# Normalised three-tap convolution, multi-head attention, projection and routed LoRA dense layer

A Trainium2 kernel in raw Bass, and a series of changes to it. Each change is traced through the code, then its result is given.

Sync, Pool, ACT, DVE and PE each run one instruction stream, and explicit semaphore counts order them. For each of 16 row tiles, DVE takes statistics, Pool raises the variance to a power, ACT or DVE scales `xn` in place, PE transposes the tile into PSUM, and ACT copies the result to `xT`. PE also runs 24 `first_unit` products, which ACT copies through four `stage` slots for Sync to store in `m_dram`. Meanwhile DVE builds `u` over the bytes of `xn`, and ACT builds `x_hi` over those of `xT`. The 24 main convolution steps follow, then attention by group and a final normalised, routed dense layer.

## The inputs

The reference program's inputs, by name, type and shape:

~~~text
L0_attn_inputs: float32 [2, 1024, 1024]
L0_attn_conv_w: float32 [3, 1024, 768]
L0_attn_conv_b: float32 [768]
L0_attn_wq: float32 [256, 16, 64]
L0_attn_bq: float32 [16, 64]
L0_attn_wk: float32 [256, 16, 64]
L0_attn_bk: float32 [16, 64]
L0_attn_wv: float32 [256, 16, 64]
L0_attn_bv: float32 [16, 64]
L0_attn_wo: float32 [16, 64, 256]
L0_attn_bo: float32 [256]
L0_attn_proj_w: float32 [256, 1024]
L0_attn_proj_b: float32 [1024]
L0_ffn_W_base: float32 [1024, 1024]
L0_ffn_b_base: float32 [1024]
L0_ffn_lora_A: float32 [16, 8, 1024]
L0_ffn_lora_B: float32 [16, 1024, 8]
L0_ffn_router_W: float32 [16, 1024]
L0_ffn_router_b: float32 [16]
L0_ffn_domain_prior: float32 [16]
L0_ffn_active: int32 [4]
~~~

## The kernel

This version passes the check below. Parts that the changes do not touch are left out, as marked.

~~~python
import math
from contextlib import ExitStack
import concourse.bass as bass
from concourse import mybir
F32 = mybir.dt.float32
F32R = mybir.dt.float32r
I32 = mybir.dt.int32
ALU = mybir.AluOpType
ACT = mybir.ActivationFunctionType
AX_X = mybir.AxisListType.X
P = 128
N, L, DM = 2, 1024, 1024
W, H, DH = 256, 16, 64
TOK = N * L
DC = DM // P
MC = 3 * W // P
WC = W // P
LT = L // P
QUADS = L // 4
QT = N * QUADS
NV = 4
EPS = 1e-5
HW_ = H * DH
GB = 2
GT = GB * P
BANK = 512
E_TOT, E_ACT, RANK = 16, 4, 8
ER = E_ACT * RANK
PRIOR_EPS = 1e-12
LORA_SCALE = 16.0 / 8.0
MASKED = -1e30
def wait(eng, sem, count):
    if isinstance(count, int) and count <= 0:
        return
    eng.wait_ge(sem, count)
class Space:
    def __init__(self, nc, ctx, prefix):
        self.nc, self.ctx, self.prefix = nc, ctx, prefix
    def sb(self, name, shape, dtype=F32):
        return self.ctx.enter_context(self.nc.sbuf_tensor(f"{self.prefix}_{name}", shape, dtype))
    def ps(self, name, shape):
        return self.ctx.enter_context(self.nc.psum_tensor(f"{self.prefix}_{name}", shape, F32))
    def sem(self, name):
        return self.ctx.enter_context(self.nc.semaphore(f"{self.prefix}_{name}"))
def three_pass(pe, out, w_hi, w_lo, x_hi, x_lo, first, last):
    pe.matmul(out, w_hi, x_hi, start=first, stop=False)
    pe.matmul(out, w_hi, x_lo, start=False, stop=False)
    return pe.matmul(out, w_lo, x_hi, start=False, stop=last)
def size_of(shape):
    return -(-4 * math.prod(shape[1:]) // 32) * 32
def place(nc, offset, tensors):
    out = []
    for name, shape, dtype in tensors:
        out.append(nc.alloc_sbuf_tensor_at(name, shape, dtype, offset=offset))
        offset += size_of(shape)
    return out
def stepped(t, offset, *dims):
    whole = t[:]
    return bass.AP(whole.tensor, whole.offset + offset, [whole.ap[0], *dims])
def network(nc, ident, x, conv_w, conv_b, wq, wk, wv, wo, pw, bq, bk, bv, bo, pb, w_base, b_base, lora_a, lora_b, router_w, router_b,
            prior, active, c_dram, m_dram, x1, out):
    DUOS = MC // 2
    NP4 = DC // 2
    NA = N * DUOS * NP4
    NK = MC * NP4
    AW, RR, WR, ST = 4, 3, 2, 4
    DVE_SCALES = (2, 5, LT - 1)
    ROW = 4 * (QUADS + 1) - 1
    P0, P1, P2, P3 = 0, QUADS + 1, 2 * (QUADS + 1), 3 * (QUADS + 1)
    O0, O1, O2, O3 = 0, 1, 2, 3
    C_A, C_B = -1.0 / 6.0, 1.0 / 12.0
    EARLY = 5
    TURN_AT = {3: (0, 1), 4: (2, 3), 5: (4, 5), 6: (6, 7)}
    LAST = MC - 1
    def act_scaled(n, j):
        return LT + j + 1 - len(DVE_SCALES) if n else sum(i not in DVE_SCALES for i in range(j + 1))
    NG = TOK // GT
    NP = H // 2
    NJ = NP * NG
    UN = 2 * GB
    OC = HW_ // P
    VT = GB * HW_ // BANK
    YT = GB * DM // BANK
    SC, NRM, TR, PV, OT, AO = 2, 3, 4, 5, 5, 6
    HEAD = 3
    def v_unit(g, i):
        n = i - 3
        return n if g < NG and 0 <= n < VT else None
    def y_unit(g, i):
        e, n = (g - 1, 0) if i == NP - 1 else (g - 2, i + 1)
        return (e, n) if 0 <= e < NG and n < YT else None
    def vcols(n):
        return n % 2, slice(n // 2 * BANK, (n // 2 + 1) * BANK)
    def ycols(n):
        return n // 2, slice(n % 2 * BANK, (n % 2 + 1) * BANK)
    TT = TOK // P
    Z = ER + E_ACT
    WZ = Z + DM
    NB = 3
    COLS = ((0, 354), (354, 708), (708, WZ))
    OFF = (Z, 0, 0)
    OUT = tuple((lo + off - Z, hi - Z) for (lo, hi), off in zip(COLS, OFF))
    KB = 3 * ER + 2
    XS = 4
    with ExitStack() as ctx:
        sp = Space(nc, ctx, "net")
        CHUNK = size_of([P, NV, QT])
        base = nc.sbuf_base
        XH = base
        XL = XH + size_of([P, DC * N * ROW])
        RAW = XL + DC * CHUNK
        WEIGHTS = RAW + size_of([P, RR, 2, 5, P])
        MZ = WEIGHTS + 2 * size_of([P, WR, 2, NV, P])
        SH = MZ + size_of([P, 2, QT])
        WQK = size_of([P, 2, WC, HW_])
        CY = SH + 2 * WQK
        sp.sb("arena", [P, (CY - base + 2 * size_of([P, MC, GT])) // 4])
        bqk_c, bv_c, bcb_c, mhalf = sp.sb("bqk_c", [P, 2, OC]), sp.sb("bv_c", [P, OC]), sp.sb("bcb_c", [P, WC + MC]), sp.sb("mhalf", [P, 1])
        bo_c, cb_c = bcb_c[:, 0:WC], bcb_c[:, WC:WC + MC]
        xT, = place(nc, XH, (("xT", [P, DC * N * ROW], F32),))
        x_hi, = place(nc, XH, (("x_hi", [P, DC, NV, QT], F32R),))
        xn, = place(nc, XL, (("xn", [P, N, LT, DM], F32),))
        u, = place(nc, XL, (("u", [P, DC, NV, QT], F32),))
        x_lo, = place(nc, XL, (("x_lo", [P, DC, NV, QT], F32R),))
        raw, w_hi, w_lo, scratch = place(nc, RAW, (("raw", [P, RR, 5, 2, P], F32), ("w_hi", [P, WR, NV, 2, P], F32R),
                                                   ("w_lo", [P, WR, NV, 2, P], F32R), ("scratch", [P, 2, QT], F32)))
        cyz, = place(nc, RAW, (("cyz", [P, TOK // P, 4, P // 4], F32),))
        maz, = place(nc, MZ, (("maz", [P, 2, QT], F32),))
        wa, = place(nc, WEIGHTS, (("wa", [P, AW, 2, 2, 2, P], F32),))
        ua, = place(nc, SH, (("ua", [P, DC, 2, QT], F32),))
        stage, cstats, cmv, cvareps, crstd, cshift = place(nc, CY, (
            ("stage", [P, ST, 2, QUADS], F32), ("cstats", [P, 2, 6], F32), ("cmv", [P, N, LT, 2], F32), ("cvareps", [P, N, LT], F32),
            ("crstd", [P, N, LT], F32), ("cshift", [P, N, LT], F32)))
        cya, maa = place(nc, CY, (("cya", [P, TOK // P, 4, P // 4], F32), ("maa", [P, 2, QT], F32)))
        cy = [cya] * LAST + [cyz]
        ma = [maa] * LAST + [maz]
        wqk_hi, wqk_lo, c_raw, c0_hi = place(nc, SH, (("wqk_hi", [P, 2, WC, HW_], F32R), ("wqk_lo", [P, 2, WC, HW_], F32R),
                                                      ("c_raw", [P, MC, GT], F32), ("c0_hi", [P, MC, GT], F32R)))
        wqk_raw, = place(nc, SH + WQK, (("wqk_raw", [P, 2, WC, HW_], F32),))
        c_lo, qf, kf = place(nc, XH, (("c_lo", [P, 2, MC, GT], F32R), ("qf", [P, 2, GT], F32), ("kf", [P, 2, GT], F32)))
        pr, pT, mask, negmax, rsum, rrec, ba_c, a_raw, r_raw, act_sb, lbias, logp, lsum, stats, mv, vareps, rstd, logit, fnegmax, expl, esum, erec, alpha, az = \
            place(nc, XL, (
                ("pr", [P, 4, UN, P], F32), ("pT", [P, 2, GB, 2 * P], F32), ("mask", [P, P], F32), ("negmax", [P, 2, UN], F32),
# ... lines 144 to 182 left out
        yp = (tuple(psum[:, b] for b in (1, 2, 4)), tuple(psum[:, b] for b in (5, 6, 3)))
        x_loaded = [[sp.sem(f"x_loaded{n}_{j}") for j in range(LT)] for n in range(N)]
        wa_loaded = [sp.sem(f"wa_loaded{i}") for i in range(AW)]
        raw_loaded = [sp.sem(f"raw_loaded{i}") for i in range(RR)]
# ... lines 187 to 206 left out
        def turned(n, j):
            i = 2 * (j % 4) if n == 0 else 2 * (j % 2)
            return psum[:, i:i + 2]
        def duo_acc(d, mi):
            return psum[:, 4 + 2 * (d % 2) + mi]
        def pair(c, n, first, second):
            row = (N * c + n) * ROW
            return stepped(xT, row + first, (second - first, 2), (1, QUADS))
        def both(c, first, second):
            return stepped(xT, N * c * ROW + first, (second - first, 2), (ROW, N), (1, QUADS))
        def by_plane(t):
            return t.rearrange("p (b i k) -> p b k i", k=4, i=32)
        def planes_of(t):
            return t.rearrange("p (b k i) -> p b k i", k=4, i=32)
        def is_step(jj):
            return 0 <= jj < NJ
        @block.sync
        def _(sync):
            def load_x(n, j):
                sync.dma_start(xn[:, n, j], x[n, j * P:(j + 1) * P, :]).then_inc(x_loaded[n][j], 16)
            def load_wa(a):
                q, p = a // NP4 % DUOS, a % NP4
                wait(sync, s["a_done"], a - AW + 1)
                sync.dma_start(wa[:, a % AW], conv_w[2 * q:2 * q + 2, p, :, 1:3].rearrange("m p t c f -> p m t c f")).then_inc(wa_loaded[a % AW], 16)
            def store_m(d, mi):
                i, n, q = 2 * d + mi, d // DUOS, d % DUOS
                sync.wait_ge(s["a_evac"], i + 1)
                sync.dma_start(m_dram[2 * q + mi, :, :, n * QUADS:(n + 1) * QUADS], stage[:, i % ST]).then_inc(a_stored[i % ST], 16)
            def load_raw(k):
                m, p = k // NP4, k % NP4
                wait(sync, s["w_lo_ready"], k - RR + 1)
                sync.dma_start(raw[:, k % RR, 0:3], conv_w[m, p]).then_inc(raw_loaded[k % RR], 16)
            def load_m(m):
                sync.dma_start(ma[m][:], m_dram[m]).then_inc(s["ma_loaded"], 16)
            def store_c(m):
                sync.wait_ge(s["cy_ready"], m + 1)
                sync.dma_start(c_dram[m], cy[m][:].rearrange("p n k i -> p (n k i)")).then_inc(s["c_stored"], 16)
            def load_c(g):
                sync.dma_start(c_raw[:], c_dram[:, :, GT * g:GT * (g + 1)].rearrange("m p l -> p m l")).then_inc(s["c_loaded"], 16)
            def first_slot(a):
                if a + AW < NA:
                    load_wa(a + AW)
                if a % NP4 == 0 and a:
                    store_m(a // NP4 - 1, 0)
                    store_m(a // NP4 - 1, 1)
                if a >= NA - RR - 4 and a < NA - 4:
                    load_raw(a - (NA - RR - 4))
# ... lines 254 to 282 left out
            def x_rows(t, g):
                return t[GT * g:GT * (g + 1), :].rearrange("(k p) d -> p k d", p=P)
            def load_tile(t):
                sync.wait_ge(s["x1_stored"], 16 * (t // GB + 1))
                sync.dma_start(x1t[t % XS][:], x1[t * P:(t + 1) * P]).then_inc(f_loaded[t % XS], 16)
            def attention_step(g, i):
# ... lines 289 to 327 left out
                if (g, i) == (9, 0):
                    sync.wait_ge(s["b_split_lo"], 1)
                    sync.wait_ge(s["sc_done"], NJ)
                    for part, r0, r1, at in ((b_hi, 0, ER, 0), (b_hi, 0, ER, ER), (b_lo, 0, ER, 2 * ER),
                                             (b_hi, ER, ER + 1, 3 * ER), (b_lo, ER, ER + 1, 3 * ER + 1)):
                        sync.dma_start(b_stack[at:at + r1 - r0, :].bitcast(F32), part[r0:r1, :].bitcast(F32)).then_inc(s["b_stacked"], 16)
            for j in range(LT):
                load_x(0, j)
            for a in range(AW):
                load_wa(a)
            for j in range(LT):
                load_x(1, j)
            sync.dma_start(cb_c[:], conv_b).then_inc(s["bias_loaded"], 16)
# ... lines 341 to 354 left out
        def _(pool):
            def power(n, j):
                pool.wait_ge(s["var_ready"], LT * n + j + 1)
                pool.tensor_tensor(crstd[:, n, j:j + 1], cvareps[:, n, j:j + 1], mhalf[:], ALU.pow).then_inc(s["rstd_ready"], 1)
            def mix(k):
                r = raw[:, k % RR]
                pool.wait_ge(s["pre_ready"], k + 1)
                pool.tensor_tensor(r[:, 2:5:2], r[:, 1:4:2], r[:, 2:5:2], ALU.add).then_inc(s["ef_ready"], 1)
            def c_low(g, h):
                m = slice(3 * h, 3 * h + 3)
                pool.wait_ge(s["c_hi_ready"], 2 * (g - 1) + h + 1)
                wait(pool, s["qk_done"], NP * (g - 1))
                wait(pool, s["v_done"], VT * (g - 1))
                pool.tensor_tensor(c_lo[:, g % 2, m], c_raw[:, m], c_hi[g % 2][:, m], ALU.subtract).then_inc(s["c_lo_ready"], 1)
            def tile_power(t):
                pool.wait_ge(s["fvar_ready"], t + 1)
                pool.tensor_tensor(rstd[:, t % 2], vareps[:, t % 2], mhalf[:], ALU.pow).then_inc(s["frstd_ready"], 1)
# ... lines 372 to 389 left out
            for n in range(N):
                for j in range(LT):
                    power(n, j)
            for k in range(NK):
# ... lines 394 to 403 left out
            def store(t):
                pool.wait_ge(s["y_ready"], NB * (t + 1))
                pool.dma_start(out[t * P:(t + 1) * P], y[:, t % 2]).then_inc(y_stored[t % 2], 16)
# ... lines 407 to 413 left out
        def _(act):
            def scale(n, j):
                act.wait_ge(s["shift_ready"], act_scaled(n, j))
                act.activation(xn[:, n, j], xn[:, n, j], ACT.Identity, bias=cshift[:, n, j:j + 1], scale=crstd[:, n, j:j + 1]).then_inc(s["xn_act"], 1)
            def tile_out(n, j):
                act.wait_ge(s["transposed"], LT * n + j + 1)
                planes = stepped(xT, n * ROW + 32 * j, (N * ROW, DC), (QUADS + 1, 4), (1, 32))
                act.activation(planes, turned(n, j).rearrange("p b (c t k) -> p (b c) k t", k=4, t=32), ACT.Copy).then_inc(s["xT_ready"], 1)
            def first_out(d):
                act.wait_ge(s["a_done"], NP4 * (d + 1))
                for mi in range(2):
                    i = 2 * d + mi
                    wait(act, a_stored[i % ST], 16 * (i // ST))
                    act.activation(stage[:, i % ST].rearrange("p v i -> p (v i)"), duo_acc(d, mi), ACT.Copy).then_inc(s["a_evac"], 1)
            def high_input(c):
                act.wait_ge(s["u_ready"], c + 1)
                act.activation(x_hi[:, c], u[:, c], ACT.Copy).then_inc(s["x_hi_ready"], 1)
            def pre_scale(k):
                r = raw[:, k % RR]
                act.wait_ge(raw_loaded[k % RR], 16 * (k // RR + 1))
                act.activation(r[:, 3], r[:, 1], ACT.Copy, scale=0.5)
                act.activation(r[:, 4], r[:, 2], ACT.Copy, scale=2.0).then_inc(s["pre_ready"], 1)
            def high_weight(k):
                act.wait_ge(s["mix_ready"], k + 1)
                if k < WR:
                    act.wait_ge(s["a_done"], NA - AW + k + 1)
                else:
                    act.wait_ge(s["unit_done"], k - WR + 1)
                act.activation(w_hi[:, k % WR], raw[:, k % RR, 1:5], ACT.Copy).then_inc(s["w_hi_ready"], 1)
            def evacuate(m):
# ... lines 444 to 449 left out
                if m == LAST:
                    act.wait_ge(s["w_lo_ready"], NK)
                else:
                    wait(act, s["c_stored"], 16 * m)
                a = acc[m % 2]
# ... lines 455 to 457 left out
            def conv_slot(k):
                if k + 1 < NK:
                    high_weight(k + 1)
                if k == 0:
                    high_input(DC - 1)
                if k % NP4 == 0 and k:
                    evacuate(k // NP4 - 1)
# ... lines 465 to 474 left out
            def last_c():
                act.wait_ge(s["head_ready"], 1)
                act.activation(c0_hi[:, LAST], cyz[:, 0:GB].rearrange("p b k i -> p (b k i)"), ACT.Copy).then_inc(s["c5_hi_ready"], 1)
            def attention_step(g, i):
                J = NP * g + i
# ... lines 480 to 498 left out
                    act.wait_ge(s["qk_done"], J + 1)
                    wait(act, s["sc_done"], J - 1)
                    act.activation(qf[:, J % 2], qkp[:, 0], ACT.Identity, bias=bqk_c[:, 0, i:i + 1])
                    act.activation(kf[:, J % 2], qkp[:, 1], ACT.Identity, bias=bqk_c[:, 1, i:i + 1]).then_inc(s["qk_ready"], 1)
                if g + 1 < NG and i in (3, 4):
                    m = slice(3 * (i - 3), 3 * (i - 3) + 3)
                    act.wait_ge(s["c_loaded"], 16 * (g + 1))
                    act.activation(c_hi[(g + 1) % 2][:, m], c_raw[:, m], ACT.Copy).then_inc(s["c_hi_ready"], 1)
                n = v_unit(g, i)
                if n is not None:
                    k, cols = vcols(n)
                    act.wait_ge(s["v_done"], VT * g + n + 1)
                    act.activation(vf[:, k, cols], vy[n % 2], ACT.Copy).then_inc(s["v_ready"], 1)
                if i == 5 and 0 <= g - 1 < NG:
                    act.wait_ge(s["a_step"], NP * g)
                    wait(act, s["yy_done"], YT * (g - 1))
                    for d in range(WC):
                        a = act.activation(by_plane(a_hi[:, d]), planes_of(ap_[:, d]), ACT.Identity, bias=ba_c[:, d:d + 1])
                    a.then_inc(s["a_hi_ready"], 1)
                if (g, i) == (0, 4):
                    act.wait_ge(s["wo_loaded"], 16)
                    for k in range(2):
                        act.activation(wo_hi[:, 4 * k:4 * k + 4], wo_raw[:, 4 * k:4 * k + 4], ACT.Copy).then_inc(s["wo_hi_ready"], 1)
                if (g, i) in ((1, 1), (1, 2)):
                    act.wait_ge(s["pw_loaded"], 16)
                    act.activation(pw_hi[:, i - 1], pw_raw[:, i - 1], ACT.Copy).then_inc(s["pw_hi_ready"], 1)
            def high_values():
                act.wait_ge(s["wv_loaded"], 16)
                for k in range(WC):
                    act.activation(wv_hi[:, k], wv_raw[:, k], ACT.Copy).then_inc(s["wv_hi_ready"], 1)
            def high_dense(c):
                act.wait_ge(s["qk_done"], NJ)
                act.wait_ge(s["fw_loaded"], 16 * DC)
                act.activation(fw_hi[:, c, Z:WZ], fw_raw[:, c, Z:WZ], ACT.Copy).then_inc(s["fw_hi_ready"], 1)
            def tile_xT(t):
                for h in range(2):
                    act.wait_ge(s["fturned"], 2 * t + h + 1)
                    if h == 0:
                        wait(act, s["y_done"], NB * (t - 1))
                    act.activation(xT_hi[:, t % 2, 4 * h:4 * h + 4].rearrange("p c t -> p (c t)"), tp[h], ACT.Copy).then_inc(s["xT_hi_ready"], 1)
            def drain_step(J):
                if J == NJ:
                    high_dense(0)
                if J == NJ + 1:
                    high_dense(1)
                if J == NJ + 2:
                    act.wait_ge(s["az_loaded"], 32 * E_ACT)
                    act.activation(fw_hi[:, :, 0:ER], a_raw[:], ACT.Copy)
                    act.activation(fw_hi[:, :, ER:Z], r_raw[:].rearrange("p e c -> p c e"), ACT.Copy).then_inc(s["az_split_hi"], 1)
                    high_dense(2)
                    high_dense(3)
                if J == NJ + 3:
                    high_dense(4)
                    tile_xT(0)
                if J == NJ + 4:
                    high_dense(5)
                    high_dense(6)
                    high_dense(7)
                if J == NJ + 5:
                    act.wait_ge(s["logp_in"], 1)
                    act.activation(logp[:], lbias[:, 1], ACT.Ln).then_inc(s["logp_ready"], 1)
                if J == NJ + 6:
                    act.wait_ge(s["b_loaded"], 16 * (E_ACT + 1))
                    act.activation(b_hi[:], b_raw[:], ACT.Copy).then_inc(s["b_split_hi"], 1)
            for j in range(LT):
                if j not in DVE_SCALES:
                    scale(0, j)
                if j:
                    tile_out(0, j - 1)
            tile_out(0, LT - 1)
            for j in range(3):
                scale(1, j)
            tile_out(1, 0)
            tile_out(1, 1)
            for j in range(3, 5):
                scale(1, j)
            first_out(0)
            tile_out(1, 2)
            tile_out(1, 3)
            for j in range(5, LT):
                scale(1, j)
            for j in range(4, LT):
                tile_out(1, j)
            first_out(1)
            first_out(2)
            for c in range(3):
                high_input(c)
            first_out(3)
            for c in range(3, 5):
                high_input(c)
            pre_scale(0)
            pre_scale(1)
            first_out(4)
            high_input(5)
            high_weight(0)
            high_input(6)
            first_out(5)
            for k in range(NK):
                conv_slot(k)
            evacuate(LAST)
            attention_step(0, 0)
            attention_step(0, 1)
            last_c()
            attention_step(0, 2)
            for J in range(HEAD, NJ):
                attention_step(J // NP, J % NP)
            for J in range(NJ, NJ + NP):
                attention_step(J // NP, J % NP)
                drain_step(J)
            for t in range(TT):
                act.wait_ge(s["fmax_ready"], t + 1)
                act.activation(expl[:], logit[:], ACT.Exp, bias=fnegmax[:], accum_out=esum[:]).then_inc(s["fexp_ready"], 1)
                act.wait_ge(s["azT_done"], t + 1)
                wait(act, s["y_done"], NB * (t - 1))
                act.activation(azsT[:, t % 2], yp[1 - t % 2][0][0:KB, 0:P], ACT.Copy).then_inc(s["azsT_ready"], 1)
                if t + 1 < TT:
                    tile_xT(t + 1)
        @block.vector
        def _(dve):
            def statistics(n, j):
                k = LT * n + j
                dve.wait_ge(x_loaded[n][j], 16)
                wait(dve, s["mv_done"], k)
                dve.bn_stats(cstats[:, 0], xn[:, n, j, 0:DM // 2])
                dve.bn_stats(cstats[:, 1], xn[:, n, j, DM // 2:DM]).then_inc(s["stats_done"], 1)
                dve.wait_ge(s["stats_done"], k + 1)
                dve.bn_aggr(cmv[:, n, j], cstats[:]).then_inc(s["mv_done"], 1)
                dve.wait_ge(s["mv_done"], k + 1)
                dve.tensor_scalar(cvareps[:, n, j:j + 1], cmv[:, n, j, 1:2], EPS, None, ALU.add).then_inc(s["var_ready"], 1)
            def finish(n, j):
                dve.wait_ge(s["rstd_ready"], LT * n + j + 1)
                if n == 0 and j in DVE_SCALES:
                    dve.tensor_scalar(xn[:, n, j], xn[:, n, j], cmv[:, n, j, 0:1], crstd[:, n, j:j + 1], ALU.subtract, ALU.mult).then_inc(s["xn_dve"], 1)
                else:
                    dve.scalar_tensor_tensor(cshift[:, n, j:j + 1], cmv[:, n, j, 0:1], -1.0, crstd[:, n, j:j + 1], ALU.mult, ALU.mult).then_inc(s["shift_ready"], 1)
            def first_inputs(n, c):
                cols = slice(n * QUADS, (n + 1) * QUADS)
                for i in range(c, c + 2):
                    dve.scalar_tensor_tensor(ua[:, i, :, cols], pair(i, n, P2, P1), -5.0, pair(i, n, P0 + 1, P3), ALU.mult, ALU.add).then_inc(s["ua_part"], 1)
                for i in range(c, c + 2):
                    dve.wait_ge(s["ua_part"], DC * n + i + 1)
                    dve.scalar_tensor_tensor(ua[:, i, :, cols], pair(i, n, P0, P3 - 1), 4.0, ua[:, i, :, cols], ALU.mult, ALU.add).then_inc(s["ua_ready"], 1)
            def inputs_of(n, c, step):
                cols = slice(n * QUADS, (n + 1) * QUADS)
                half = slice(c % 2 * QUADS, (c % 2 + 1) * QUADS)
                dve.scalar_tensor_tensor(scratch[:, :, half], pair(c, n, P0, P1), -4.0, pair(c, n, P2, P3), ALU.mult, ALU.add)
                dve.tensor_tensor(u[:, c, 0:2, cols], pair(c, n, P2, P3), pair(c, n, P0, P1), ALU.subtract).then_inc(s["pair_ready"], 1)
                dve.wait_ge(s["pair_ready"], 2 * step - 1)
                dve.scalar_tensor_tensor(u[:, c, 2, cols], u[:, c, 0, cols], 2.0, u[:, c, 1, cols], ALU.mult, ALU.add)
                dve.scalar_tensor_tensor(u[:, c, 3, cols], u[:, c, 0, cols], -2.0, u[:, c, 1, cols], ALU.mult, ALU.add).then_inc(s["pair_ready"], 1)
                dve.wait_ge(s["pair_ready"], 2 * step)
                dve.tensor_tensor(u[:, c, 0, cols], scratch[:, 1, half], scratch[:, 0, half], ALU.add)
                return dve.tensor_tensor(u[:, c, 1, cols], scratch[:, 1, half], scratch[:, 0, half], ALU.subtract)
            def inputs(c):
                step = EARLY + c + 1
                if c < EARLY:
                    inputs_of(1, c, step).then_inc(s["u_ready"], 1)
                    return
                wait(dve, s["u_ready"], c)
                for n in range(N):
                    cols = slice(n * QUADS, (n + 1) * QUADS)
                    dve.scalar_tensor_tensor(scratch[:, :, cols], pair(c, n, P0, P1), -4.0, pair(c, n, P2, P3), ALU.mult, ALU.add)
                dve.tensor_tensor(u[:, c, 0:2].rearrange("p v (n i) -> p v n i", n=N), both(c, P2, P3), both(c, P0, P1), ALU.subtract).then_inc(s["pair_ready"], 1)
                dve.wait_ge(s["pair_ready"], 2 * step - 1)
# ... lines 663 to 667 left out
            def low_input(c):
                dve.wait_ge(s["x_hi_ready"], c + 1)
                dve.tensor_tensor(x_lo[:, c], u[:, c], x_hi[:, c], ALU.subtract).then_inc(s["x_lo_ready"], 1)
            def mix(k):
                r = raw[:, k % RR]
                tap = r[:, 0:1].to_broadcast([P, 2, 2, P])
                dve.wait_ge(s["ef_ready"], k + 1)
                dve.tensor_tensor(r[:, 1:4:2], r[:, 2:5:2], tap, ALU.add)
                dve.tensor_tensor(r[:, 2:5:2], r[:, 2:5:2], tap, ALU.subtract).then_inc(s["mix_ready"], 1)
            def low_weight(k):
                dve.wait_ge(s["w_hi_ready"], k + 1)
                if k < WR:
                    dve.wait_ge(s["a_done"], NA - WR + k + 1)
                dve.tensor_tensor(w_lo[:, k % WR], raw[:, k % RR, 1:5], w_hi[:, k % WR], ALU.subtract).then_inc(s["w_lo_ready"], 1)
# ... lines 682 to 699 left out
            def ends(m, lo, hi):
                o = cy[m][:, lo:hi]
                m5, m0 = (ma[m][:, v].rearrange("p (b i) -> p b i", i=32)[:, lo:hi] for v in range(2))
                dve.tensor_tensor(o[:, :, O0], o[:, :, O0], m0, ALU.add)
                return dve.scalar_tensor_tensor(o[:, :, O3], o[:, :, O3], 8.0, m5, ALU.mult, ALU.add)
# ... lines 705 to 722 left out
            def attention_step(g, i):
                J = NP * g + i
# ... lines 725 to 766 left out
            def tile_statistics(t):
                par = t % 2
                dve.wait_ge(f_loaded[t % XS], 16 * (t // XS + 1))
                wait(dve, s["fmv_done"], t - 1)
                dve.bn_stats(stats[:, par, 0], x1t[t % XS][:, 0:DM // 2])
                dve.bn_stats(stats[:, par, 1], x1t[t % XS][:, DM // 2:DM]).then_inc(s["fstats_done"], 1)
            def variance(t):
                par = t % 2
                dve.wait_ge(s["fstats_done"], t + 1)
                dve.bn_aggr(mv[:, par], stats[:, par]).then_inc(s["fmv_done"], 1)
                dve.wait_ge(s["fmv_done"], t + 1)
                dve.tensor_scalar(vareps[:, par], mv[:, par, 1:2], EPS, None, ALU.add).then_inc(s["fvar_ready"], 1)
            def tile_scale(t):
                par = t % 2
                dve.wait_ge(s["frstd_ready"], t + 1)
                wait(dve, s["fturned"], 2 * (t - 1))
                if t == 1:
                    dve.wait_ge(s["pT_done"], NJ)
                dve.tensor_scalar(fxn[par][:], x1t[t % XS][:], mv[:, par, 0:1], rstd[:, par], ALU.subtract, ALU.mult).then_inc(s["fxn_ready"], 1)
            def low_xT(t):
                for h in range(2):
                    dve.wait_ge(s["xT_hi_ready"], 2 * t + h + 1)
                    dve.tensor_tensor(xT_lo[:, t % 2, 4 * h:4 * h + 4].rearrange("p c t -> p (c t)"), tp[h],
                                      xT_hi[:, t % 2, 4 * h:4 * h + 4].rearrange("p c t -> p (c t)"), ALU.subtract).then_inc(s["xT_lo_ready"], 1)
# ... lines 791 to 802 left out
                dve.wait_ge(s["rec_ready"], t + 1)
                dve.tensor_scalar(alpha[:], expl[:], erec[:], LORA_SCALE, ALU.mult, ALU.mult).then_inc(s["alpha_ready"], 1)
                dve.wait_ge(s["alpha_ready"], t + 1)
                dve.tensor_tensor(az[:].rearrange("p (e r) -> p e r", r=RANK), zp[:, 0:ER].rearrange("p (e r) -> p e r", r=RANK),
                                  alpha[:].unsqueeze(2).to_broadcast([P, E_ACT, RANK]), ALU.mult).then_inc(s["az_ready"], 1)
                dve.wait_ge(s["az_ready"], t + 1)
                wait(dve, s["azT_done"], t - 1)
                dve.tensor_copy(azs[:, par, 0:ER], az[:]).then_inc(s["azs_hi_ready"], 1)
                dve.tensor_copy(azs[:, par, 2 * ER:3 * ER], az[:])
                dve.wait_ge(s["azs_hi_ready"], t + 1)
                dve.tensor_tensor(azs[:, par, ER:2 * ER], az[:], azs[:, par, 0:ER], ALU.subtract).then_inc(s["azs_ready"], 1)
            def tile_outputs(t, b):
                dve.wait_ge(s["y_done"], NB * t + b + 1)
                if b == 0:
                    wait(dve, y_stored[t % 2], 16 * (t // 2))
                lo, hi = OUT[b]
                dve.tensor_tensor(y[:, t % 2, lo:hi], yp[t % 2][b][:, OFF[b]:OFF[b] + hi - lo], x1t[t % XS][:, lo:hi], ALU.add).then_inc(s["y_ready"], 1)
            def low_dense(c):
                dve.wait_ge(s["fw_hi_ready"], c + 1)
                dve.tensor_tensor(fw_lo[:, c, Z:WZ], fw_raw[:, c, Z:WZ], fw_hi[:, c, Z:WZ], ALU.subtract).then_inc(s["fw_lo_ready"], 1)
            def drain_step(J):
                if J == NJ - 16:
                    tile_statistics(0)
                if J == NJ - 15:
                    variance(0)
                if J == NJ - 13:
                    tile_scale(0)
                    dve.memset(azs[:, :, 3 * ER:KB].bitcast(F32), 1.0).then_inc(s["ones_ready"], 1)
                    dve.wait_ge(s["lbias_loaded"], 32 * E_ACT)
                    dve.tensor_scalar(lbias[:, 1], lbias[:, 1], PRIOR_EPS, None, ALU.add).then_inc(s["logp_in"], 1)
                if J == NJ:
                    low_dense(0)
                if J == NJ + 1:
                    low_dense(1)
                if J == NJ + 2:
                    dve.wait_ge(s["az_split_hi"], 1)
                    dve.tensor_tensor(fw_lo[:, :, 0:ER], a_raw[:], fw_hi[:, :, 0:ER], ALU.subtract)
                    dve.tensor_tensor(fw_lo[:, :, ER:Z], r_raw[:].rearrange("p e c -> p c e"), fw_hi[:, :, ER:Z], ALU.subtract).then_inc(s["az_split_lo"], 1)
                    low_dense(2)
                    low_dense(3)
                if J == NJ + 3:
                    low_dense(4)
                    low_xT(0)
                if J == NJ + 4:
                    low_dense(5)
                    low_dense(6)
                    low_dense(7)
                if J == NJ + 5:
                    dve.wait_ge(s["logp_ready"], 1)
                    dve.tensor_tensor(lsum[:], logp[:], lbias[:, 0], ALU.add).then_inc(s["lsum_ready"], 1)
                if J == NJ + 6:
                    dve.wait_ge(s["b_split_hi"], 1)
                    dve.tensor_tensor(b_lo[:], b_raw[:], b_hi[:], ALU.subtract).then_inc(s["b_split_lo"], 1)
            dve.memset(stepped(xT, P0 + QUADS, (ROW, DC * N), (1, 1)), 0.0)
            dve.memset(stepped(xT, P3 - 1, (ROW, DC * N), (1, 1)), 0.0).then_inc(s["pads_ready"], 1)
            for j in range(LT):
                statistics(0, j)
                if j:
                    finish(0, j - 1)
            finish(0, LT - 1)
            dve.wait_ge(s["pads_ready"], 1)
            dve.wait_ge(s["xT_ready"], LT)
            for c in range(0, DC, 2):
                first_inputs(0, c)
            for j in range(LT):
                statistics(1, j)
                if j:
                    finish(1, j - 1)
            finish(1, LT - 1)
            for c in range(EARLY):
                wait(dve, s["transposed"], LT + 2 * (c - LT // 2) + 2 if c >= LT // 2 else 0)
                inputs_of(0, c, c + 1)
            dve.wait_ge(s["xT_ready"], N * LT)
            for c in range(0, DC, 2):
                first_inputs(1, c)
            for c in range(DC):
                if c == DC - 2:
                    mix(0)
                    mix(1)
                inputs(c)
                if c:
                    low_input(c - 1)
                if c == DC - 2:
                    low_weight(0)
            for k in range(NK):
                conv_slot(k)
            for k in range(WC):
                dve.wait_ge(s["wv_hi_ready"], k + 1)
                dve.tensor_tensor(wv_lo[:, k], wv_raw[:, k], wv_hi[:, k], ALU.subtract).then_inc(s["wv_lo_ready"], 1)
            dve.wait_ge(s["unit_done"], NP4 * LAST + 1)
            dve.wait_ge(s["c0_hi_ready"], 1)
            dve.tensor_tensor(c_lo[:, 0, 0:LAST], c_raw[:, 0:LAST], c0_hi[:, 0:LAST], ALU.subtract).then_inc(s["c0_lo_ready"], 1)
            halves(LAST)
            sums(LAST, 0, GB).then_inc(s["add_done"], 1)
            dve.wait_ge(s["add_done"], 1)
            ends(LAST, 0, GB).then_inc(s["head_ready"], 1)
            dve.wait_ge(s["c5_hi_ready"], 1)
            dve.tensor_tensor(c_lo[:, 0, LAST], cyz[:, 0:GB].rearrange("p b k i -> p (b k i)"), c0_hi[:, LAST], ALU.subtract).then_inc(s["c5_lo_ready"], 1)
            dve.wait_ge(s["mask_ready"], 4)
            for J in range(HEAD):
                attention_step(0, J)
            sums(LAST, GB, TOK // P).then_inc(s["add_done"], 1)
            dve.wait_ge(s["add_done"], 2)
            ends(LAST, GB, TOK // P).then_inc(s["cy_ready"], 1)
            for J in range(HEAD, NJ + NP - 1):
                attention_step(J // NP, J % NP)
                drain_step(J)
            tile_statistics(1)
            dve.wait_ge(s["lsum_ready"], 1)
            gate(0)
            for J in range(NJ + NP - 1, NJ + NP + 3):
                attention_step(J // NP, J % NP)
            for t in range(TT):
                if t:
                    if t + 1 < TT:
                        tile_statistics(t + 1)
                    gate(t)
                if t + 1 < TT:
                    tile_scale(t + 1)
                    low_xT(t + 1)
                for b in range(NB):
                    tile_outputs(t, b)
        @block.tensor
        def _(pe):
            def normalised(n, j):
                if n == 0:
                    wait(pe, s["xn_dve"], j + 1 - act_scaled(0, j))
                pe.wait_ge(s["xn_act"], act_scaled(n, j))
            def transpose_tile(n, j):
                normalised(n, j)
                wait(pe, s["xT_ready"], j - 3 if n == 0 else LT + j - 1)
                for c in range(DC):
                    t = pe.transpose(turned(n, j)[:, c // 4, (c % 4) * P:(c % 4 + 1) * P], xn[:, n, j, c * P:(c + 1) * P], ident[:])
                t.then_inc(s["transposed"], 1)
            def first_unit(a):
                n, p, d = a // (DUOS * NP4), a % NP4, a // NP4
                pe.wait_ge(wa_loaded[a % AW], 16 * (a // AW + 1))
                if p == 0:
                    if d == 0:
                        pe.wait_ge(s["xT_ready"], LT)
                    wait(pe, s["a_evac"], 2 * (d - 1))
                for c in range(2 * p, 2 * p + 2):
# ... lines 945 to 965 left out
            def setup_bias():
                pe.wait_ge(s["wo_loaded"], 16)
                for d in range(WC):
                    for c in range(OC):
                        mm = pe.matmul(ap_[:, 0, d:d + 1], wo_raw[:, c, d * P:(d + 1) * P], bv_c[:, c:c + 1], start=(c == 0), stop=(c == OC - 1))
                mm.then_inc(s["bvo_done"], 1)
# ... lines 972 to 988 left out
            def projection(e, n):
# ... lines 990 to 995 left out
                elif e + 1 < NG:
                    pe.wait_ge(s["v_ready"], VT * (e + 1) + n + 3)
                else:
                    pe.wait_ge(s["x1_ready"], YT * (e - 1) + n + 3)
                k, cols = ycols(n)
# ... lines 1001 to 1004 left out
            def attention_step(g, i):
                J = NP * g + i
# ... lines 1007 to 1017 left out
                if is_step(jj):
# ... lines 1019 to 1021 left out
                    if j in (0, NP // 2):
                        pe.wait_ge(s["v_ready"], VT * (jj // NP) + (2 if j == 0 else VT))
                    for b in range(GB):
                        for h in range(2):
# ... lines 1026 to 1072 left out
            def tile_transposes(t):
                pe.wait_ge(s["fxn_ready"], t + 1)
                for h in range(2):
                    if t == 0:
                        pe.wait_ge(s["qk_ready" if h == 0 else "x1_ready"], NJ if h == 0 else YT * (NG - 1))
                    if t == 1 and h == 1:
                        pe.wait_ge(s["x1_ready"], YT * NG)
                    wait(pe, s["xT_lo_ready"], 2 * (t - 1) + h + 1)
                    for c in range(4 * h, 4 * h + 4):
                        tr = pe.transpose(tp[h][:, (c % 4) * P:(c % 4 + 1) * P], fxn[t % 2][:, c * P:(c + 1) * P], ident[:])
                    tr.then_inc(s["fturned"], 1)
            def dense(t, b):
# ... lines 1085 to 1101 left out
                if b == 0:
                    mm.then_inc(s["z_done"], 1)
            for j in range(LT):
                transpose_tile(0, j)
            for a in range(NA):
                first_unit(a)
                for j in TURN_AT.get(a, ()):
                    transpose_tile(1, j)
            for k in range(NK):
# ... lines 1111 to 1140 left out
def program(nc, x, conv_w, conv_b, wq, wk, wv, wo, pw, bq, bk, bv, bo, pb, w_base, b_base, lora_a, lora_b, router_w, router_b,
            prior, active, c_dram, m_dram, x1_dram, out):
    with nc.sbuf_tensor("ident", [P, P], F32) as ident:
        with nc.semaphore("ident_zero") as ident_zero, nc.semaphore("ident_ready") as ident_ready, nc.Block() as block:
            @block.gpsimd
            def _(pool):
                pool.memset(ident[:], 0.0).then_inc(ident_zero, 1)
                pool.wait_ge(ident_zero, 1)
                pool.affine_select(out=ident[:], in_=ident[:], compare_op=ALU.not_equal, fill=1.0, base=0,
                                   pattern=[[-1, P]], channel_multiplier=1).then_inc(ident_ready, 1)
                pool.wait_ge(ident_ready, 1)
# ... lines 1152 to 1154 left out
def kernel(**inputs):
# ... lines 1156 to 1179 left out
    for name, a in laid_out.items():
        a = np.ascontiguousarray(a)
        arrays[f"in_{name}"] = a
        args.append(nc.dram_tensor(f"in_{name}", a.shape, mybir.dt.from_np(a.dtype), kind="ExternalInput").ap())
    c_dram = nc.dram_tensor("c_scratch", (MC, P, TOK), F32, kind="Internal").ap()
    m_dram = nc.dram_tensor("m_scratch", (MC, P, 2, N * L // 4), F32, kind="Internal").ap()
    x1_dram = nc.dram_tensor("x1_scratch", (N, L, DM), F32, kind="Internal").ap()
    out = nc.dram_tensor("out_0", (N, L, DM), F32, kind="ExternalOutput").ap()
# ... lines 1188 to 1190 left out
~~~

## The check

Each version is built for the chip and then run in the instruction-level simulator with its race detector on. The run must end, and the outputs must be finite and agree with the reference within bounds. A version can fail by a data race (a PSUM bank conflict among them), a semaphore race, a deadlock, NaN or inf, wrong values, a read of memory that it has not written, or a refusal by the build. The simulator fills memory that was never written with NaN and refuses most reads of bytes that still belong to an earlier tile.

## Change 1, to the kernel above

~~~diff
--- before.py
+++ after.py
@@ -69,8 +69,8 @@
     P0, P1, P2, P3 = 0, QUADS + 1, 2 * (QUADS + 1), 3 * (QUADS + 1)
     O0, O1, O2, O3 = 0, 1, 2, 3
     C_A, C_B = -1.0 / 6.0, 1.0 / 12.0
-    EARLY = 5
-    TURN_AT = {3: (0, 1), 4: (2, 3), 5: (4, 5), 6: (6, 7)}
+    EARLY = 4
+    TURN_AT = {4: (0, 1), 5: (2, 3), 6: (4, 5), 7: (6, 7)}
     LAST = MC - 1
     def act_scaled(n, j):
         return LT + j + 1 - len(DVE_SCALES) if n else sum(i not in DVE_SCALES for i in range(j + 1))
~~~

The change lowers `EARLY` from 5 to 4 and moves each pair of second-sequence transposes in `TURN_AT` one `first_unit` later. Two things are to be checked: whether PE, ACT and sync can still meet each other's waits when `first_unit(4)` precedes `transpose_tile(1, 0)`, and whether `u[:, 4]`, now written only in `inputs`, has correct `pair_ready` steps and finished `xn` readers beneath it.

`load_wa(4)` waits for `a_done` 1. `first_unit(4)` asks for `a_evac` 0, which `wait` drops. `transpose_tile(1, 0)` and `transpose_tile(1, 1)` need `xn_act` 6 and 7 and `xT_ready` 7 and 8, all from ACT work ahead of `tile_out(1, 0)`. The loads for units 5 to 7 wait for `a_done` 2, 3 and 4. The pairs behind them need `xT_ready` 9/10, 11/12 and 13/14, given by the preceding pairs' `tile_out` calls. `first_out(0)`, ahead of `tile_out(1, 2)`, needs `a_done` 4; `first_unit(8)` and `store_m` then find `a_evac` 2. No circle closes.

`u[:, c]` holds 2048 floats and an `xn` tile 1024, so `u[:, 4]` lies over `xn[:, 1, 0]` and `xn[:, 1, 1]`. The early loop makes steps 1 to 4, and `inputs(0)` to `inputs(3)` steps 5 to 8: 16 `pair_ready` increments. `inputs(4)` is step 9; its subtraction brings 17, exactly `2 * step - 1`. It stands behind `dve.wait_ge(s["xT_ready"], N * LT)`, whose last `tile_out` waited for `transposed` 16. Every `xn` read has finished.

Verdict: it passes the check.

Result: the version passed the check.

## Change 2, on top of change 1

~~~diff
--- before.py
+++ after.py
@@ -566,16 +566,16 @@
                 if j:
                     tile_out(0, j - 1)
             tile_out(0, LT - 1)
+            first_out(0)
             for j in range(3):
                 scale(1, j)
             tile_out(1, 0)
             tile_out(1, 1)
-            for j in range(3, 5):
+            for j in range(3, 6):
                 scale(1, j)
-            first_out(0)
             tile_out(1, 2)
             tile_out(1, 3)
-            for j in range(5, LT):
+            for j in range(6, LT):
                 scale(1, j)
             for j in range(4, LT):
                 tile_out(1, j)
@@ -586,10 +586,10 @@
             first_out(3)
             for c in range(3, 5):
                 high_input(c)
+            first_out(4)
+            high_input(5)
             pre_scale(0)
             pre_scale(1)
-            first_out(4)
-            high_input(5)
             high_weight(0)
             high_input(6)
             first_out(5)
~~~

The change reorders the ACT stream: `first_out(0)` moves ahead of `scale(1, 0)`, `scale(1, 5)` ahead of `tile_out(1, 2)`, and `first_out(4)` and `high_input(5)` ahead of the `pre_scale` calls. Two things are to be checked: whether `a_done` can reach `NP4` without any later ACT work, and whether `u_ready` can reach 6 before DVE's `mix(0)` needs `pre_scale(0)` through `ef_ready`.

In the version it starts from, `TURN_AT` begins at 4, so PE runs units 0 to 4 before `transpose_tile(1, 0)`. Units 0 to 3 need the first `wa` loads, which wait for no unit, and `xT_ready` 8, completed by `tile_out(0, LT - 1)` just ahead of `first_out(0)`. Unit 0's `a_evac` count is -2, and units 1 to 3 ask for none. DVE builds the first-sequence `ua` behind that same `xT_ready` count. `a_done` reaches 4 while ACT stands at `first_out(0)`. The `first_out` order stays 0 to 5, so `a_evac` keeps its meaning. `scale(1, 5)` waits only for `shift_ready` 11 from DVE.

`mix(0)` stands at `c == DC - 2`, behind `inputs(5)`, the sixth to raise `u_ready`. Up to there DVE's last wait on ACT is `low_input(4)`, for `x_hi_ready` 5, given by `high_input(4)` ahead of `first_out(4)`. `first_out(4)` wants `a_done` 20 and 32 on `a_stored[0]` and `a_stored[1]`. Unit 16 needs `a_evac` 6, and those slots' second stores 5 and 6, all given by `first_out(2)`. Nothing there needs `pre_scale(0)`, so ACT arrives at it.

Verdict: it passes the check.

Result: the version passed the check.

## Change 3, to the kernel above

~~~diff
--- before.py
+++ after.py
@@ -870,7 +870,6 @@
                     finish(1, j - 1)
             finish(1, LT - 1)
             for c in range(EARLY):
-                wait(dve, s["transposed"], LT + 2 * (c - LT // 2) + 2 if c >= LT // 2 else 0)
                 inputs_of(0, c, c + 1)
             dve.wait_ge(s["xT_ready"], N * LT)
             for c in range(0, DC, 2):
~~~

The change deletes DVE's wait on `transposed` from the loop over `EARLY` that calls `inputs_of(0, c, c + 1)`. Two things are to be checked: whether the `xT_ready` wait for `LT` covers all PE reads of the `xn` tiles under `u[:, 0]` to `u[:, 3]`, and whether `u[:, 4]` is written only after `transpose_tile(1, 0)` and `transpose_tile(1, 1)` have read `xn`.

`u[:, c]` holds 4 × 512 = 2048 floats, an `xn` tile holds 1024, and both tensors start at `XL`. `u[:, 0]` to `u[:, 3]` therefore lie over the eight tiles of `xn[:, 0]`. DVE has waited for `xT_ready` 8, whose last increment is `tile_out(0, 7)`, itself behind `transposed` 8. The Trainium skill's page "TensorE: Matmul & The Clock Gate" states that matmuls complete in program order, so all 64 transposes have read their tiles. This place holds.

`EARLY` is 5, so the loop also reaches `c` 4, and `u[:, 4]` lies over `xn[:, 1, 0]` and `xn[:, 1, 1]`. There the deleted line asked for 8 + 0 + 2 = 10, the count that those two transposes complete. What remains is `xT_ready` 8 and DVE's own `pair_ready`; the wait for `N * LT` comes after the loop.

PE reaches `transpose_tile(1, 0)` only after `first_unit(3)` and ACT's `scale(1, 0)`. Nothing holds DVE's subtraction into `u[:, 4, 0:2]` until that transpose has read `xn[:, 1, 0]`. The read and the write race.

Verdict: it fails with a data race.

Result: the version failed with a data race.

~~~text
RaceCondition: Single-core race (core 0)
WRITE(u_73) without proper synchronization with prior op READ(xn_72) which is PE instruction #97, but this WRITE is only synchronized with PE instructions through #64.
Prior Instruction I-4753 :  PE Matmult wait:S[net_xT_ready]>=7 out=[dt.float32@net_psum_set:[[4096, 128], [1, 128]]] in=[dt.float32@ident_set:[[128, 128], [1, 128]], dt.float32@xn_72_set+8192:[[16384, 128], [1, 128]]] start_tensor_calc=True stop_tensor_calc=True is_transpose=True tile_size=(128, 128) tile_position=(0, 0) 
Current Instruction I-2800 : DVE TensorTensor out=[dt.float32@u_73_set+8192:[[16384, 128], [512, 2], [1, 256]]] in=[dt.float32@xT_70_set+8730:[[16432, 128], [257, 2], [1, 256]], dt.float32@xT_70_set+8216:[[16432, 128], [257, 2], [1, 256]]] op=AluOpType.subtract  update:S[net_pair_ready]++1
~~~
